# A change to a kernel

A Trainium2 kernel in Tile for eight cores. Each change is traced through the code before it is run; then its result is given, and at the end why.

## The reference

~~~python
import numpy as np
import jax
import jax.numpy as jnp
def _softmax(x, axis=-1):
    return jax.nn.softmax(x, axis=axis)
def _gelu(x):
    return jax.nn.gelu(x, approximate=True)
def _silu(x):
    return jax.nn.silu(x)
def _sigmoid(x):
    return jax.nn.sigmoid(x)
def _layernorm(x, axis=-1, eps=1e-5):
    m = jnp.mean(x, axis=axis, keepdims=True)
    v = jnp.var(x, axis=axis, keepdims=True)
    return (x - m) / jnp.sqrt(v + eps)
def _scatter_add(tgt, idx, src, axis=0):
    return tgt.at[idx].add(src)
def _segment_sum(src, seg, n):
    return jax.ops.segment_sum(src, seg, n)
kernel_name = 'mk_conv_preact_d1_conv_nchw256_20b66c'
def setup_float32(seed: int = 0):
    np.random.seed(seed)
    _w = jnp.asarray
    def _rec_inputs():
        import jax
        import jax.numpy as jnp
        _gk = jax.random.key(0)
        x = -2.928e-05 + 0.1 * jax.random.normal(jax.random.fold_in(_gk, 1), (4, 256, 64, 64), jnp.float32)
        return x
    x = _rec_inputs()
    def _L0_conv_setup():
        import jax, jax.numpy as jnp
        import numpy as np
        B, C, H, W = (4, 256, 64, 64)
        CI = C // 2
        EPS = 1e-05
        key = jax.random.key(0)
        ks = jax.random.split(key, 3)
        return {'x': jax.random.normal(ks[0], (B, C, H, W), dtype=jnp.float32) * 0.1, 'g_w': jax.random.normal(ks[1], (CI, C), dtype=jnp.float32) * 0.05, 'g_b': jnp.zeros((CI,), dtype=jnp.float32), 'W_w': jax.random.normal(ks[2], (C, CI), dtype=jnp.float32) * 0.05, 'W_b': jnp.zeros((C,), dtype=jnp.float32), 'gamma': jnp.ones((C,), dtype=jnp.float32), 'beta': jnp.zeros((C,), dtype=jnp.float32)}
    _L0_conv_all = _L0_conv_setup()
    _L0_conv_in = {k: v for k, v in _L0_conv_all.items() if k in ('g_w', 'g_b', 'W_w', 'W_b', 'gamma', 'beta', )}
    del _L0_conv_all
    return {
        "x": x,
        "L0_conv_g_w": _L0_conv_in["g_w"],
        "L0_conv_g_b": _L0_conv_in["g_b"],
        "L0_conv_W_w": _L0_conv_in["W_w"],
        "L0_conv_W_b": _L0_conv_in["W_b"],
        "L0_conv_gamma": _L0_conv_in["gamma"],
        "L0_conv_beta": _L0_conv_in["beta"],
    }
def reference_float32(x, L0_conv_g_w, L0_conv_g_b, L0_conv_W_w, L0_conv_W_b, L0_conv_gamma, L0_conv_beta):
    import jax
    import jax.numpy as jnp
    def _L0_conv_ref(x, g_w, g_b, W_w, W_b, gamma, beta):
        import jax, jax.numpy as jnp
        import numpy as np
        B, C, H, W = (4, 256, 64, 64)
        CI = C // 2
        EPS = 1e-05
        b, c, h, w = x.shape
        n = h * w
        ci = g_w.shape[0]
        g_x = jnp.einsum('oc,bchw->bohw', g_w, x) + g_b[None, :, None, None]
        g_x = g_x.reshape(b, ci, n).transpose(0, 2, 1)
        theta = x.reshape(b, c, n).transpose(0, 2, 1)
        phi = x.reshape(b, c, n)
        f = jnp.einsum('bnc,bcm->bnm', theta, phi)
        attn = jax.nn.softmax(f, axis=-1)
        y = jnp.einsum('bnm,bmc->bnc', attn, g_x)
        y = y.transpose(0, 2, 1).reshape(b, ci, h, w)
        wy = jnp.einsum('oc,bchw->bohw', W_w, y) + W_b[None, :, None, None]
        mean = wy.mean(axis=(0, 2, 3))
        var = wy.var(axis=(0, 2, 3))
        wy = (wy - mean[None, :, None, None]) * jax.lax.rsqrt(var[None, :, None, None] + EPS)
        wy = wy * gamma[None, :, None, None] + beta[None, :, None, None]
        return wy + x
    def _gn(v, G=32, eps=1e-5):
        B_, C_, H_, W_ = v.shape
        g = v.reshape(B_, G, C_ // G, H_, W_)
        m = jnp.mean(g, axis=(2, 3, 4), keepdims=True)
        s = jnp.var(g, axis=(2, 3, 4), keepdims=True)
        return ((g - m) / jnp.sqrt(s + eps)).reshape(v.shape)
    def _ln_c(v, eps=1e-6):
        m = jnp.mean(v, axis=1, keepdims=True)
        s = jnp.var(v, axis=1, keepdims=True)
        return (v - m) / jnp.sqrt(s + eps)
    def _ln_t(v, eps=1e-5):
        m = jnp.mean(v, axis=-1, keepdims=True)
        s = jnp.var(v, axis=-1, keepdims=True)
        return (v - m) / jnp.sqrt(s + eps)
    def _to_tokens(v):
        B_, C_, H_, W_ = v.shape
        return v.reshape(B_, C_, H_ * W_).transpose(0, 2, 1)
    def _from_tokens(t, like):
        B_, C_, H_, W_ = like.shape
        return t.transpose(0, 2, 1).reshape(B_, C_, H_, W_)
    x = x + _L0_conv_ref(_gn(x), L0_conv_g_w, L0_conv_g_b, L0_conv_W_w, L0_conv_W_b, L0_conv_gamma, L0_conv_beta)
    return x
_drawn_inputs = setup_float32
def setup_float32(seed=0):
    import zlib
    import numpy as np
    out = dict(_drawn_inputs(seed))
    spreads = {'L0_conv_g_b': (0.0, 0.1),
     'L0_conv_W_b': (0.0, 0.1),
     'L0_conv_gamma': (1.0, 0.2),
     'L0_conv_beta': (0.0, 0.1)}
    factors = {}
    for name, (base, spread) in spreads.items():
        noise = np.random.default_rng([zlib.crc32(name.encode()), seed]).standard_normal(out[name].shape)
        drawn = base * np.exp(spread * noise) if base else spread * noise
        out[name] = jnp.asarray(drawn.astype(out[name].dtype))
    for name, factor in factors.items():
        out[name] = (out[name] * factor).astype(out[name].dtype)
    return out
def setup_inputs():
    return {k: jnp.asarray(v).astype(jnp.bfloat16) for k, v in setup_float32(0).items()}
def reference(**inputs):
    out = reference_float32(**{k: v.astype(jnp.float32) for k, v in inputs.items()})
    return jax.tree.map(lambda v: v.astype(jnp.bfloat16), out)
~~~

## The kernel

This version passes the check below.

~~~python
import numpy as np
import concourse.bass as bass
from concourse import mybir
from concourse.libnrt import get_dma_mask_from_physical, logical_to_physical_core_id, PhysicalAddress
F32 = mybir.dt.float32
BF = mybir.dt.bfloat16
AF = mybir.ActivationFunctionType
ALU = mybir.AluOpType
AX = mybir.AxisListType
PS = bass.MemoryType.PSUM
POOL = mybir.EngineType.Pool
NP = 4096
NTOT = 4 * NP
S_SH, T_SH, N_MID = 46.0, -34.0, 256.0
N_LO, N_HI = 156.0, 386.0
HALF = 0.5 + 2.0 ** -8
CROSS = {0: (4, 6), 1: (5, 7), 2: (4, 6), 3: (5, 7)}
def input_shard_spec():
    return {}
def kernel(tc, ins, outs):
    nc = tc.nc
    x, out = ins["x"], outs[0]
    xv = x.rearrange("b (h p) y w -> p b h (y w)", p=128)
    ov = out.rearrange("b (h p) y w -> p b h (y w)", p=128)
    with tc.tile_pool(name="keep", bufs=1) as kp, tc.tile_pool(name="wk", bufs=2) as wk, \
            tc.tile_pool(name="sm", bufs=4) as sm, \
            tc.tile_pool(name="pf", bufs=2, space=PS) as pf, \
            tc.tile_pool(name="pa", bufs=4, space=PS) as pa:
        def ftile():
            return pf.tile([128, 1024], F32, name="f", tag="f")
        def atile():
            return pa.tile([128, 512], F32, name="acc", tag="acc")
        pid = nc.partition_id()
        batch = pid // 2
        half = pid % 2
        nhalf = (pid + 1) % 2
        xs = kp.tile([128, 2, NP], BF, name="xs")
        chunks = [(0, 512), (512, 512), (1024, 512), (1536, 256), (1792, 256)]
        for c0, w in chunks:
            nc.sync.dma_start(out=xs[:, :, c0:c0 + w], in_=xv[:, bass.ds(batch, 1), :, bass.ds(half * 2048 + c0, w)])
        gwr = kp.tile([128, 256], BF, name="gwr")
        nc.sync.dma_start(out=gwr[:], in_=ins["L0_conv_g_w"][:, :])
        wwr = kp.tile([128, 2, 128], BF, name="wwr")
        nc.sync.dma_start(out=wwr[:], in_=ins["L0_conv_W_w"].rearrange("(h p) c -> p h c", p=128))
        gb2 = kp.tile([128, 2, 2], BF, name="gb2")
        nc.sync.dma_start(out=gb2[:, 0, :], in_=ins["L0_conv_gamma"].rearrange("(h p) -> p h", p=128))
        nc.sync.dma_start(out=gb2[:, 1, :], in_=ins["L0_conv_beta"].rearrange("(h p) -> p h", p=128))
        xr = kp.tile([128, 2, 2, NP], BF, name="xr")
        xr3k = kp.tile([128, 2048], BF, name="xr3k")
        cs = kp.tile([128, 2, 128], F32, name="cs")
        nc.gpsimd.memset(cs[:, 0], 0.0625)
        nc.gpsimd.memset(cs[:, 1], 1.0)
        cgv = cs[:, 0].rearrange("p (j i) -> p j i", i=8)
        nc.gpsimd.affine_select(cgv, cgv, pattern=[[-8, 16], [0, 8]], compare_op=ALU.is_ge, fill=0.0, base=0, channel_multiplier=1)
        nc.gpsimd.affine_select(cgv, cgv, pattern=[[8, 16], [0, 8]], compare_op=ALU.is_ge, fill=0.0, base=7, channel_multiplier=-1)
        cg = kp.tile([128, 128], BF, name="cg")
        nc.gpsimd.tensor_scalar(cg[:], cs[:, 0], 2.0, None, op0=ALU.mult)
        nc.gpsimd.affine_select(cs[:, 1], cs[:, 1], pattern=[[-1, 128]], compare_op=ALU.is_equal, fill=0.0, base=0, channel_multiplier=1)
        idb = kp.tile([128, 128], BF, name="idb")
        nc.gpsimd.tensor_copy(idb[:], cs[:, 1])
        mhalf = kp.tile([128, 128], BF, name="mhalf")
        nc.gpsimd.memset(mhalf[:], -HALF)
        eps = kp.tile([128, 1], F32, name="eps")
        nc.vector.memset(eps[:], 1e-5)
        oneb = kp.tile([128, 1], BF, name="oneb")
        nc.vector.memset(oneb[:], 1.0)
        mh = kp.tile([128, 8], F32, name="mh")
        nc.vector.memset(mh[:], -0.5)
        wbias = kp.tile([128, 1], F32, name="wbias")
        nc.vector.memset(wbias[:], T_SH - N_MID / 2)
        st = kp.tile([128, 5, 6], F32, name="st")
        sa = kp.tile([128, 6], F32, name="sa")
        nc.vector.memset(sa[:, 5:6], 1e-5)
        p1s = atile()
        warm = ftile()
        def keep_warm(n):
            for _ in range(n):
                nc.tensor.matmul(warm[:, 0:512], cg[:], xs[:, 1, 0:512], start=True, stop=True)
        mv = kp.tile([128, 2, 3], F32, name="mv")
        bm = kp.tile([128, 2], F32, name="bm")
        gwT = kp.tile([128, 2, 128], BF, name="gwT")
        WT = kp.tile([128, 2, 128], BF, name="WT")
        mvall = kp.tile([128, 8, 6], F32, name="mvall")
        nc.gpsimd.memset(mvall[:], 0.0)
        with tc.manual_schedule(engines={mybir.EngineType.PE}):
            for i, (c0, w) in enumerate(chunks):
                nc.vector.bn_stats(st[:, i, :], xs[:, 0, c0:c0 + w])
                junk = wk.tile([128, 512], BF, name="junk", tag="T", bufs=9)
                nc.scalar.activation(junk[:, :w], xs[:, 1, c0:c0 + w], AF.Square, scale=2048.0 ** -0.5, accum_out=sa[:, i:i + 1])
                for c in range(c0, c0 + w, 256):
                    nc.tensor.matmul(p1s[:, 0:256], cg[:], xs[:, 1, c:c + 256], start=(c == 0), stop=(c == 1792))
            junk = wk.tile([128, 512], BF, name="junk", tag="T", bufs=9)
            nc.scalar.activation(junk[:, 0:256], p1s[:, 0:256], AF.Identity, scale=1.0 / 2048, accum_out=mv[:, 1, 0:1])
            nc.vector.bn_aggr(bm[:], st[:].rearrange("p k s -> p (k s)"))
            nc.vector.tensor_reduce(mv[:, 1, 2:3], sa[:], axis=AX.X, op=ALU.add)
            nc.vector.tensor_copy(mv[:, 0, 0:1], bm[:, 0:1])
            nc.vector.tensor_scalar(bm[:, 1:2], bm[:, 1:2], 1e-5, None, op0=ALU.add)
            nc.vector.tensor_scalar(mv[:, :, 1], mv[:, :, 0], -1.0, None, op0=ALU.mult)
            mv_ins = nc.vector.scalar_tensor_tensor(mv[:, 0, 2:3], bm[:, 0:1], bm[:, 0:1], bm[:, 1:2], op0=ALU.mult, op1=ALU.add)
            with tc.issue_after(mv_ins.ins):
                nc.vector.memset(xs[:, 0, 2048::512], 0.0)
            for h in range(2):
                pt = atile()
                ptb = pt[:].bitcast(BF)
                nc.tensor.transpose(ptb[:, :128], gwr[:, h * 128:(h + 1) * 128], idb[:])
                nc.tensor.transpose(ptb[:, 128:256], wwr[:, h, :], idb[:])
                nc.scalar.copy(gwT[:, h, :], ptb[:, :128])
                nc.scalar.copy(WT[:, h, :], ptb[:, 128:256])
            keep_warm(6)
            with tc.collective(replica_groups=[list(range(8))], shared_outs=[mvall[:]], sems=1) as cc:
                cc.remote_dma_broadcast_einops(mvall[:], mv[:].rearrange("p h s -> p (h s)"), remote_sem=cc.sems[0], repeat="R p f -> S p R f")
                cc.wait_inc(cc.sems[0], 16, acquire=[mvall[:]], expected_ns=2000)
            pg = atile()
            for t in range(2):
                nc.tensor.matmul(pg[:, 0:6], cs[:, 0], mvall[:, bass.ds(batch * 2 + t, 1), :].rearrange("p b s -> p (b s)"), start=(t == 0), stop=(t == 1))
            keep_warm(6)
        ab = kp.tile([128, 2, 2], F32, name="ab")
        va = kp.tile([128, 2], F32, name="va")
        nms = kp.tile([128, 2, 2], F32, name="nms")
        nm = nms[:, :, 0]
        pgo = pg[:, 0:6].rearrange("p (h s) -> p h s", h=2)
        nc.vector.tensor_copy(nms[:], pgo[:, :, 1:3])
        for h in range(2):
            nc.vector.scalar_tensor_tensor(va[:, h:h + 1], pgo[:, h, 0:1], nm[:, h:h + 1], nms[:, h, 1:2], op0=ALU.mult, op1=ALU.add)
        nc.gpsimd.tensor_tensor(ab[:, 0, :], va[:], mh[:, 0:2], ALU.pow)
        ab_ins = nc.vector.tensor_tensor(ab[:, 1, :], nm, ab[:, 0, :], ALU.mult)
        for k, (c_even, c_odd) in enumerate(((2048, 512), (2560, 0), (3072, 1536), (3584, 1024))):
            tc.keep_in_program_order(nc.sync.dma_start(
                out=xs[:, :, 2048 + k * 512:2560 + k * 512],
                in_=xv[:, bass.ds(batch, 1), :, bass.ds(nhalf * (c_even - c_odd) + c_odd, 512)]))
        for h in range(2):
            tc.keep_in_program_order(nc.sync.dma_start(out=xr[:, 0, h, :], in_=xv[:, 1, h, :]))
        loads = [(1, h, 0) for h in range(2)]
        for h in range(2):
            tc.keep_in_program_order(nc.sync.dma_start(out=xr[:, 1, h, 2048:4096], in_=xv[:, 2, h, 2048:4096]))
        UP = kp.tile([128, 16384], BF, name="UP")
        u = UP[:, 0:8192].rearrange("p (h n) -> p h n", h=2)
        phr = UP[:, 8192:12288].bitcast(F32)
        nn = kp.tile([128, 16], F32, name="nn")
        wcol = kp.tile([128, 16], F32, name="wcol")
        gk = kp.tile([128, 32, 132], BF, name="gk")
        gkf = gk[:].rearrange("p k c -> p (k c)").bitcast(F32).rearrange("p (k c) -> p k c", c=66)
        rbv = gkf[:, :, 65]
        nc.gpsimd.memset(gk[:, 0:16, 129:130], 0.0)
        def prelude(g):
            u2 = xr[:, 1, :, :]
            if g == 0:
                for k in range(2):
                    sl = slice(k * 512, (k + 1) * 512)
                    for h in range(2):
                        nc.vector.tensor_scalar(u[:, h, sl], xs[:, h, sl], nm[:, h:h + 1], ab[:, 0, h:h + 1], op0=ALU.add, op1=ALU.mult)
                    for h in range(2):
                        if h == 0 and k == 1:
                            nc.vector.tensor_tensor(u2[:, h, sl], u[:, h, sl], u[:, h, sl], ALU.mult)
                        else:
                            nc.scalar.activation(u2[:, h, sl], xs[:, h, sl], AF.Square, scale=ab[:, 0, h:h + 1], bias=ab[:, 1, h:h + 1])
                return
            sl = slice(g * 1024, (g + 1) * 1024)
            for h in range(2):
                tc.keep_in_program_order(nc.gpsimd.tensor_scalar(u[:, h, sl], xs[:, h, sl], nm[:, h:h + 1], ab[:, 0, h:h + 1], op0=ALU.add, op1=ALU.mult))
            if g == 1:
                for h in range(2):
                    tc.keep_in_program_order(nc.gpsimd.tensor_tensor(u2[:, h, sl], u[:, h, sl], u[:, h, sl], ALU.mult))
                tc.keep_in_program_order(nc.gpsimd.tensor_tensor(u2[:, 0, sl], u2[:, 0, sl], u2[:, 1, sl], ALU.add))
        def halves(g):
            return (0, 1) if g == 0 else (0,)
        def norms(g, ks=(0, 8)):
            u2 = xr[:, 1, :, g * 1024:(g + 1) * 1024]
            pn = atile()
            for k in range(*ks):
                for h in halves(g):
                    nc.tensor.matmul(pn[:, k:k + 1], u2[:, h, k * 128:(k + 1) * 128], oneb[:], start=(h == 0), stop=(h == halves(g)[-1]))
            return slice(g * 8 + ks[0], g * 8 + ks[1]), pn[:, ks[0]:ks[1]]
        def biases(ts, pn):
            nc.vector.tensor_scalar(rbv[:, ts], pn, -HALF, S_SH, op0=ALU.mult, op1=ALU.add)
        def weights(ts, pn):
            nc.vector.tensor_scalar(nn[:, ts], pn, N_HI, None, op0=ALU.min)
            nc.scalar.activation(wcol[:, ts], nn[:, ts], AF.Exp, bias=wbias[:], scale=HALF)
        def shift(g, k):
            u2 = xr[:, 1, :, g * 1024:(g + 1) * 1024]
            f = atile()
            for h in halves(g):
                nc.tensor.matmul(f[:], mhalf[:], u2[:, h, k * 512:(k + 1) * 512], start=(h == 0), stop=(h == halves(g)[-1]))
            return f
        def copyshift(g, k, f):
            nc.scalar.copy(phr[:, g * 1024 + k * 512:g * 1024 + (k + 1) * 512], f[:])
        def values(t4):
            f = atile()
            for k in range(4):
                for h in range(2):
                    nc.tensor.matmul(f[:, k * 128:(k + 1) * 128], u[:, h, (t4 + k) * 128:(t4 + k + 1) * 128], gwT[:, h, :], start=(h == 0), stop=(h == 1))
            return f
        def weighted(t4, f):
            w = wcol[:, t4:t4 + 4].unsqueeze(2)
            nc.vector.tensor_tensor(gk[:, t4:t4 + 4, 0:128], f[:].rearrange("p (k c) -> p k c", k=4), w.broadcast_to([128, 4, 128]), ALU.mult)
            nc.vector.tensor_copy(gk[:, t4:t4 + 4, 128:129], w)
        for g in range(2):
            prelude(g)
        psend = kp.tile([128, 12, 129], F32, name="psend")
        PLACE = {4: 0, 5: 4, 6: 8, 7: 0}
        precv = kp.tile([128, 16, 129], F32, name="precv")
        yT = kp.tile([128, 4, 512], BF, name="yT")
        ws = kp.tile([128, 62], F32, name="ws")
        wsr = ws[:, 0:60].rearrange("p (h k s) -> p h k s", h=2, s=6)
        wsall = kp.tile([128, 8, 62], F32, name="wsall")
        T = {}
        def qkdiag(j, keys, low, hooks=None):
            e = wk.tile([128, 10, 128], BF, name="e", tag="e3" if j == 3 else "e", bufs=1 if j == 3 else 8)
            t = wk.tile([128, 10, 128], BF, name="T", bufs=9)
            base = (0, 4, 7, 9)
            for tt in range(2):
                f = ftile()
                fs = wk.tile([128, 2, 512], F32, name="fs", tag="fs")
                for i in range(2):
                    k0 = j * 512 + (tt * 2 + i) * 128
                    for h in range(2):
                        nc.tensor.matmul(f[:, i * 512 + (tt * 2 + i) * 128:(i + 1) * 512], u[:, h, k0:k0 + 128], u[:, h, k0:(j + 1) * 512],
                                         start=(h == 0), stop=(h == 1))
                if hooks is not None and tt == 0:
                    yield
                for i in range(2):
                    r = tt * 2 + i
                    k0, c0 = j * 512 + r * 128, r * 128
                    fr = f[:, i * 512 + c0:(i + 1) * 512]
                    nc.vector.tensor_tensor(fs[:, i, c0:], fr, phr[:, k0:(j + 1) * 512], ALU.add)
                    if hooks is not None and r in hooks:
                        hooks[r]()
                    nc.scalar.activation(e[:, base[r]:base[r] + 4 - r, :].rearrange("p c n -> p (c n)"), fs[:, i, c0:], AF.Exp, bias=rbv[:, j * 4 + r:j * 4 + r + 1])
                    keys.append((j * 4 + r, lambda q, r=r: e[:, base[r] + q - r, :], tuple(range(r, 4))))
                if tt == 1:
                    nc.sync.dma_start_transpose(out=t[:, 0:9], in_=e[:, 0:9].rearrange("p c n -> p (c n)"))
                yield
            for c in range(1, 4):
                low.append((j * 4 + c, lambda q, c=c: t[:, base[q] + c - q, :], tuple(range(c))))
        def qkb(j, b, keys):
            cj = slice(j * 512, (j + 1) * 512)
            e = wk.tile([128, 4, 512], BF, name="e", bufs=8)
            for tt in range(2):
                f = ftile()
                for i in range(2):
                    k0 = b * 512 + (tt * 2 + i) * 128
                    for h in range(2):
                        nc.tensor.matmul(f[:, i * 512:(i + 1) * 512], u[:, h, k0:k0 + 128], u[:, h, cj], start=(h == 0), stop=(h == 1))
                fs = wk.tile([128, 2, 512], F32, name="fs", tag="fs")
                nc.vector.tensor_tensor(fs[:], f[:].rearrange("p (i n) -> p i n", i=2),
                                        phr[:, cj].unsqueeze(1).broadcast_to([128, 2, 512]), ALU.add)
                for i in range(2):
                    kt = b * 4 + tt * 2 + i
                    nc.scalar.activation(e[:, tt * 2 + i, :], fs[:, i, :], AF.Exp, bias=rbv[:, kt:kt + 1])
                if tt == 0:
                    yield
            t = wk.tile([128, 4, 4, 128], BF, name="T", bufs=9)
            nc.sync.dma_start_transpose(out=t[:].rearrange("p q c r -> p (q c) r"), in_=e[:].rearrange("p t n -> p (t n)"))
            T[(j, b)] = t
            keys += [(b * 4 + t_, lambda q, e=e, t_=t_: e[:, t_, q * 128:(q + 1) * 128], (0, 1, 2, 3)) for t_ in range(4)]
            if (j, b) in ((0, 2), (0, 3)):
                lb, lh, lk = loads.pop(0)
                lsl = slice(lk * 2048, (lk + 1) * 2048)
                tc.keep_in_program_order(nc.sync.dma_start(out=xr[:, lb, lh, lsl], in_=xv[:, lb + 1, lh, lsl]))
            yield
        def mix(gen, *work):
            mm = [w for ws_ in work for w in ws_]
            for n in (len(mm) // 2, len(mm)):
                next(gen)
                while mm and n > 0:
                    mm.pop(0)()
                    n -= 1
            for w in mm:
                w()
            for _ in gen:
                pass
        def tkeys(j, only=None):
            keys = []
            for (a, b), t in T.items():
                if b == j and only in (None, a):
                    keys += [(a * 4 + c, lambda q, t=t, c=c: t[:, q, c, :], (0, 1, 2, 3)) for c in range(4)]
            return keys
        def av(keys, acc, first, last, qs=(0, 1, 2, 3)):
            mm = [(kt, q, lhs) for kt, lhs, kq in keys for q in kq if q in qs]
            calls = []
            for n, (kt, q, lhs) in enumerate(mm):
                start = first and all(m[1] // 2 != q // 2 for m in mm[:n])
                stop = last and all(m[1] // 2 != q // 2 for m in mm[n + 1:])
                calls.append(lambda kt=kt, q=q, lhs=lhs, start=start, stop=stop: nc.tensor.matmul(
                    acc[q // 2][:, (q % 2) * 256:(q % 2) * 256 + 129], lhs(q), gk[:, kt, :129], start=start, stop=stop))
            return calls
        def run(calls):
            for c in calls:
                c()
        def aview(a):
            return a[:].rearrange("p (q c) -> p q c", q=2)[:, :, 0:129]
        stat_no = [0]
        def clamp(q):
            nc.vector.tensor_scalar(precv[:, q, 128:129], precv[:, q, 128:129], 1e-37, None, op0=ALU.max)
        def reciprocals(j, n=4, q0=0):
            rd = sm.tile([128, 4, 1], F32, name="rd")
            tc.keep_in_program_order(nc.vector.reciprocal(rd[:, :n], precv[:, j * 4 + q0:j * 4 + q0 + n, 128:129]))
            return rd
        def divide(j, rd, n=4, q0=0, dve=0):
            z = precv[:, j * 4 + q0:j * 4 + q0 + n, :]
            y = wk.tile([128, 4, 128], BF, name="y", bufs=3)
            if dve:
                nc.vector.tensor_tensor(y[:, :dve], z[:, :dve, 0:128], rd[:, :dve].broadcast_to([128, dve, 128]), ALU.mult)
            for q in range(dve, n):
                nc.scalar.activation(y[:, q, :], z[:, q, 0:128], AF.Copy, scale=rd[:, q, :])
            return y
        def project(j, y, n=4, q0=0, tile=atile):
            f = tile()
            fb = f[:].bitcast(BF)
            for q in range(n):
                nc.tensor.transpose(fb[:, q * 128:(q + 1) * 128], y[:, q, :], idb[:])
            yt = yT[:, j, q0 * 128:(q0 + n) * 128]
            nc.scalar.copy(yt, fb[:, 0:n * 128])
        def products(j, n=4, q0=0):
            f = ftile() if n > 2 else atile()
            w = 512 if n > 2 else 256
            fh = [f[:, h * w:h * w + n * 128] for h in range(2)]
            for h in range(2):
                nc.tensor.matmul(fh[h], WT[:, h, :], yT[:, j, q0 * 128:(q0 + n) * 128], start=True, stop=True)
            stat_no[0] += 1
            return stat_no[0] - 1, fh
        def stats(p, hs=(0, 1)):
            for h in hs:
                nc.vector.bn_stats(wsr[:, h, p[0], :], p[1][h])
        yall = UP[:].rearrange("p (s r n) -> p s r n", s=4, r=8)
        def arms():
            for arm in tc.SwitchCoreId([POOL], n=128):
                log = arm.logical
                base = log - log % 8
                def to(r):
                    me = logical_to_physical_core_id(log, 0)
                    ph = logical_to_physical_core_id(base + r, 0)
                    pa_ = PhysicalAddress.from_phys(ph)
                    mask = 0xFFFF if ph == me else get_dma_mask_from_physical(me, ph)
                    return dict(pid=pa_.pnc, routing_id=pa_.rid, dma_engine_mask=mask)
                n0 = 0
                for r in range(8):
                    a_, b_ = logical_to_physical_core_id(base + r, 0), logical_to_physical_core_id(base, 0)
                    n0 += 16 if a_ == b_ else bin(get_dma_mask_from_physical(a_, b_)).count("1")
                yield log % 8, to, n0
        PEO = mybir.EngineType.PE
        yp = kp.tile([128, 12, 129], F32, name="yp")
        def new():
            return [atile(), atile()]
        def send(j, acc):
            for i in range(2):
                last = nc.vector.tensor_copy(psend[:, PLACE[j] + 2 * i:PLACE[j] + 2 * i + 2, :], aview(acc[i]))
            return last
        def keep(j, acc):
            for i in range(2):
                nc.scalar.copy(yp[:, j * 4 + 2 * i:j * 4 + 2 * i + 2, :], aview(acc[i]))
        def add(j, acc):
            for i in range(2):
                q = slice(j * 4 + 2 * i, j * 4 + 2 * i + 2)
                nc.vector.tensor_tensor(yp[:, q, :], aview(acc[i]), yp[:, q, :], ALU.add)
        def merge(j):
            q = slice(j * 4, j * 4 + 4)
            nc.vector.tensor_tensor(precv[:, q, :], precv[:, q, :], yp[:, q, :], ALU.add)
        K = {(j, b): [] for j in range(4) for b in list(range(j, 4)) + list(CROSS[j])}
        L = {j: [] for j in range(4)}
        def blk(j, b):
            return qkdiag(j, K[j, j], L[j]) if b == j else qkb(j, b, K[j, b])
        def exchange(c0):
            with tc.collective(replica_groups=[list(range(8))], shared_outs=[precv[:, c0 * 4:c0 * 4 + 8]], sems=1, alternate_barrier_sems=True) as cc:
                (r_ex,) = cc.sems
                for rank, to, n0 in arms():
                    for i in range(2):
                        d, q = (c0 + (i ^ (rank % 2))) * 4, PLACE[4 + c0 + i]
                        cc.remote_dma(precv[:, d:d + 4, :], psend[:, q:q + 4, :], remote_sem=r_ex, **to(rank ^ 1))
                    cc.wait_inc(r_ex, 32, acquire=[precv[:, c0 * 4:c0 * 4 + 8]], expected_ns=3500)
        with tc.manual_schedule(engines={PEO, mybir.EngineType.DVE, mybir.EngineType.Activation}):
            g00 = qkdiag(0, K[0, 0], L[0], hooks={1: lambda: weights(*pn0)})
            next(g00)
            sh0 = shift(0, 0)
            pn0 = norms(0, (0, 4))
            nc.vector.tensor_copy(phr[:, 0:256], sh0[:, 0:256])
            nc.scalar.copy(phr[:, 256:512], sh0[:, 256:512])
            biases(*pn0)
            for _ in g00:
                pass
            pn1 = norms(0, (4, 8))
            biases(*pn1)
            weights(*pn1)
            weighted(0, values(0))
            g01 = blk(0, 1)
            sh1 = shift(0, 1)
            copyshift(0, 1, sh1)
            next(g01)
            next(g01)
            weighted(4, values(4))
            acc0 = new()
            mix(blk(1, 1), av(K[0, 0], acc0, True, False))
        with tc.manual_schedule(engines={PEO}):
            gbf = kp.tile([128, 2, 2], F32, name="gbf")
            tc.keep_in_program_order(nc.gpsimd.tensor_copy(gbf[:], gb2[:]))
            pn2 = norms(1)
            biases(*pn2)
            weights(*pn2)
            for k in range(2):
                copyshift(1, k, shift(1, k))
            mix(blk(0, 2), av(K[0, 1], acc0, False, False))
            for t4 in (8, 12):
                weighted(t4, values(t4))
            nc.vector.tensor_reduce(ws[:, 60:61], rbv[:, 0:16], axis=AX.X, op=ALU.min)
            nc.vector.tensor_reduce(ws[:, 61:62], rbv[:, 0:16], axis=AX.X, op=ALU.max)
            mix(blk(0, 3), av(L[0], acc0, False, False))
            for g in (2, 3):
                prelude(g)
            with tc.collective(replica_groups=[list(range(8))], shared_outs=[gk[:, 16:32]], sems=1, alternate_barrier_sems=True) as cc:
                (r_g,) = cc.sems
                for rank, to, n0 in arms():
                    for i in range(4):
                        d = 16 + 4 * (i ^ (1 - rank % 2))
                        cc.remote_dma(gkf[:, d:d + 4, :], gkf[:, 4 * i:4 * i + 4, :], remote_sem=r_g, **to(rank ^ 1))
                    cc.wait_inc(r_g, 64, acquire=[gk[:, 16:32]], expected_ns=3500)
            mix(blk(1, 2), av(K[0, 2], acc0, False, False))
            mix(blk(1, 3), av(K[0, 3], acc0, False, True))
            keep(0, acc0)
            pga = atile()
            for t in range(2):
                nc.tensor.matmul(pga[:, 0:24].rearrange("p (b s) -> p b s", s=6), cs[:, 0], mvall[:].rearrange("p (b t) s -> p b t s", t=2)[:, :, t, :],
                                 start=(t == 0), stop=(t == 1))
            gst = kp.tile([128, 4, 2, 3], F32, name="gst")
            aball = kp.tile([128, 4, 4], F32, name="aball")
            A1 = kp.tile([128, 4, 2], F32, name="A1")
            B1 = kp.tile([128, 4, 2], F32, name="B1")
            nc.scalar.copy(gst[:].rearrange("p b h s -> p (b h s)"), pga[:, 0:24])
            nc.vector.tensor_tensor(A1[:], gst[:, :, :, 0], gst[:, :, :, 1], ALU.mult)
            nc.vector.tensor_tensor(A1[:], A1[:], gst[:, :, :, 2], ALU.add)
            nc.gpsimd.tensor_tensor(aball[:, :, 0:2], A1[:], mh[:].rearrange("p (b h) -> p b h", h=2), ALU.pow)
            nc.vector.tensor_tensor(aball[:, :, 2:4], gst[:, :, :, 1], aball[:, :, 0:2], ALU.mult)
            nc.vector.tensor_tensor(B1[:], aball[:, :, 2:4], gbf[:, 1, :].unsqueeze(1).broadcast_to([128, 4, 2]), ALU.add)
            nc.gpsimd.tensor_scalar(A1[:], aball[:, :, 0:2], 1.0, None, op0=ALU.add)
            tiles = [(b, gg, h) for g0 in range(2) for b in range(4) for gg in (g0, g0 + 2) for h in range(2)]
            raw3 = [UP[:, 12288:14336], UP[:, 14336:16384], xr3k[:]]
            xr3 = [None, None, xr3k[:]]
            def res(b, gg, h):
                sl = slice(gg * 1024, (gg + 1) * 1024)
                if b == 3:
                    return xr3[2 * h + gg // 2][:, gg % 2 * 1024:gg % 2 * 1024 + 1024]
                return xs[:, h, sl] if b == 0 else xr[:, b - 1, h, sl]
            def residual1(b, gg, h):
                r = x_ = res(b, gg, h)
                if b == 3:
                    x_ = raw3[2 * h + gg // 2][:, gg % 2 * 1024:gg % 2 * 1024 + 1024]
                return nc.gpsimd.tensor_scalar(r, x_, A1[:, b, h:h + 1], B1[:, b, h:h + 1], op0=ALU.mult, op1=ALU.add)
            def residual(b, ks=range(4)):
                for _, gg, h in [t for t in tiles if t[0] == b and 2 * t[2] + t[1] // 2 in ks]:
                    tc.keep_in_program_order(residual1(b, gg, h))
            acc1 = new()
            mix(blk(2, 2), av(K[1, 1], acc1, True, False), av(tkeys(1, 0), acc1, False, False))
            mix(blk(2, 3), av(K[1, 2], acc1, False, False), av(L[1], acc1, False, False))
            residual(0)
            for i in range(3):
                tc.keep_in_program_order(nc.sync.dma_start(out=raw3[i], in_=xv[:, 3, i // 2, i % 2 * 2048:i % 2 * 2048 + 2048]))
            mix(blk(3, 3), av(K[1, 3], acc1, False, True))
            keep(1, acc1)
            acc2 = new()
            mix(blk(0, 4), av(K[2, 2], acc2, True, False), av(L[2], acc2, False, False))
            mix(blk(2, 4), av(K[2, 3], acc2, False, False), av(tkeys(2, 0), acc2, False, False))
            residual(1)
            mix(blk(1, 5), av(tkeys(2, 1), acc2, False, True))
            keep(2, acc2)
            acc4 = new()
            mix(blk(3, 5), av(tkeys(4, 0), acc4, True, False))
            residual(2)
            residual(3, (2,))
            mix(blk(0, 6), av(tkeys(4, 2), acc4, False, True))
            send(4, acc4)
            acc5 = new()
            mix(blk(2, 6), av(tkeys(5, 1), acc5, True, False))
            mix(blk(1, 7), av(tkeys(5, 3), acc5, False, True))
            send(5, acc5)
        exchange(0)
        with tc.manual_schedule(engines={PEO}):
            accb = new()
            mix(blk(3, 7), av(K[0, 4], accb, True, False), av(K[0, 6], accb, False, True))
            add(0, accb)
            acc6 = new()
            run(av(tkeys(6, 0), acc6, True, False))
            run(av(tkeys(6, 2), acc6, False, True))
            send(6, acc6)
            raw3.append(wk.tile([128, 2048], BF, name="xr3", tag="e", bufs=8))
            tc.keep_in_program_order(nc.sync.dma_start(out=raw3[3][:], in_=xv[:, 3, 1, 2048:4096]))
            xr3.append(raw3[3])
            for i in range(2):
                xr3[i] = wk.tile([128, 2048], BF, name="xr3", tag="fs")
            residual(3, (0, 1))
        tc.keep_in_program_order(nc.gpsimd.memset(wsall[:], 0.0))
        with tc.manual_schedule(engines={PEO}):
            sdum = sm.tile([128, 1], F32, name="sdum")
            nc.scalar.activation(sdum[:], K[3, 7][3][1](3)[:, 0:1], AF.Sqrt)
            acc1 = new()
            run(av(K[1, 5], acc1, True, False))
            run(av(K[1, 7], acc1, False, True))
            add(1, acc1)
            clamp(slice(0, 8))
            merge(0)
            rd0 = reciprocals(0)
            y0 = divide(0, rd0, dve=4)
            merge(1)
            rd1 = reciprocals(1)
            y1 = divide(1, rd1)
            accb = new()
            run(av(K[2, 4], accb, True, False))
            run(av(K[2, 6], accb, False, True))
            add(2, accb)
            acc7 = new()
            run(av(tkeys(7, 1), acc7, True, False))
            acc3 = new()
            own3 = [K[3, 3], tkeys(3, 0), tkeys(3, 1), tkeys(3, 2), L[3], K[3, 5], K[3, 7]]
            c01 = [c for i, k in enumerate(own3) for c in av(k, acc3, i == 0, i == 6, qs=(0, 1))]
            c23 = [c for i, k in enumerate(own3) for c in av(k, acc3, i == 0, i == 6, qs=(2, 3))]
            run(c01[:24])
            run(av(tkeys(7, 3), acc7, False, True))
            send(7, acc7)
            project(0, y0, tile=ftile)
            run(c01[24:36])
            p0 = products(0)
            project(1, y1)
            stats(p0)
            run(c01[36:])
            p1_ = products(1)
        exchange(2)
        residual(3, (3,))
        with tc.manual_schedule(engines={PEO, mybir.EngineType.DVE, mybir.EngineType.Activation}):
            def total(q0, part):
                q = slice(q0, q0 + part.shape[1])
                nc.vector.tensor_tensor(precv[:, q, :], part, precv[:, q, :], ALU.add)
            clamp(slice(8, 16))
            merge(2)
            rd2 = reciprocals(2)
            y2 = divide(2, rd2, dve=4)
            total(12, aview(acc3[0]))
            rd3a = reciprocals(3, 2, 0)
            stats(p1_)
            run(c23[:26])
            project(2, y2)
            y3a = divide(3, rd3a, 2, 0)
            run(c23[26:40])
            p2 = products(2)
            stats(p2, (0,))
            run(c23[40:])
            project(3, y3a, 2, 0)
            total(14, aview(acc3[1]))
            rd3b = reciprocals(3, 2, 2)
            p3a = products(3, 2, 0)
            y3b = divide(3, rd3b, 2, 2, dve=1)
            project(3, y3b, 2, 2)
            stats(p2, (1,))
            stats(p3a)
            stats(products(3, 2, 2))
            warm = ftile()
            keep_warm(8)
        with tc.collective(replica_groups=[list(range(8))], shared_outs=[UP[:], wsall[:]], sems=3, alternate_barrier_sems=True) as cc:
            r_a, r_y, r_m = cc.sems
            for rank, to, n0 in arms():
                for j in range(4):
                    if j == 3:
                        cc.remote_dma(wsall[:, rank, :], ws[:], remote_sem=r_m, **to(0))
                    cc.remote_dma(yall[:, j, rank, :], yT[:, j, :], remote_sem=r_y if j > 1 else r_a, **to(0))
                if rank == 0:
                    cc.wait_inc(r_a, 2 * n0, acquire=[UP[:, 0:8192]], expected_ns=1000)
                    cc.wait_inc(r_m, n0, acquire=[wsall[:]], expected_ns=1500)
                    cc.wait_inc(r_y, 2 * n0, acquire=[UP[:, 8192:16384]], expected_ns=3000)
        SRC = {0: (0, 0), 1: (0, 1), 2: (1, 0), 3: (1, 1)}
        KIND = "HDHCBPBCPBCBPBCBPBCBPBCBPBCBCBCB"
        with tc.If(pid == 0):
            mw = kp.tile([128, 2, 2], F32, name="mw")
            sd = kp.tile([128, 2], F32, name="sd")
            sc = kp.tile([128, 2], F32, name="sc")
            dg = gwr[:].rearrange("p (h c) -> p h c", h=2)
            tb = kp.tile([128, 2], F32, name="tb")
            Ws = kp.tile([128, 2, 128], BF, name="Ws")
            ok = kp.tile([128, 3], F32, name="ok")
            okb = kp.tile([128, 1], BF, name="okb")
            oki = kp.tile([1, 1], mybir.dt.int32, name="oki")
            def coefficients():
                nc.scalar.activation(sd[:], mw[:, :, 1], AF.Sqrt, bias=eps[:])
                nc.vector.scalar_tensor_tensor(tb[:], mw[:, :, 0], -1.0, gbf[:, 0, :], op0=ALU.mult, op1=ALU.mult)
                nc.vector.reciprocal(sd[:], sd[:])
                nc.vector.tensor_tensor(sc[:], sd[:], gbf[:, 0, :], ALU.mult)
                nc.vector.tensor_tensor(tb[:], sd[:], tb[:], ALU.mult)
                for h in range(2):
                    nc.vector.tensor_scalar(dg[:, h, :], idb[:], sc[:, h:h + 1], None, op0=ALU.mult)
                p1 = atile()
                for h in range(2):
                    nc.tensor.matmul(p1[:, h * 128:(h + 1) * 128], wwr[:, h, :], dg[:, h, :], start=True, stop=True)
                return p1
            def scaled(p1):
                nc.scalar.copy(Ws[:], p1[:, 0:256].rearrange("p (h c) -> p h c", h=2))
            with tc.manual_schedule(engines={PEO, mybir.EngineType.DVE, mybir.EngineType.Activation, mybir.EngineType.Pool, mybir.EngineType.SP}):
                for h in range(2):
                    nc.vector.bn_aggr(mw[:, h, :], wsall[:, :, h * 30:(h + 1) * 30])
                first = []
                for b, gg, h in tiles[:3]:
                    f = ftile() if len(first) < 2 else None
                    fk = [f[:, 0:512], f[:, 512:1024]] if f is not None else [atile()[:], atile()[:]]
                    for k in range(2):
                        nc.tensor.matmul(fk[k], WT[:, h, :], yall[:, SRC[gg][1] * 2 + k, 2 * b + SRC[gg][0], :], start=True, stop=True)
                    first.append(fk)
                warm = atile()
                keep_warm(5)
                p1 = coefficients()
                os = {}
                def half(n, k, act):
                    b, gg, h = tiles[n]
                    if n not in os:
                        os[n] = wk.tile([128, 1024], BF, name="o", tag="T", bufs=9)
                    o = os[n][:, k * 512:(k + 1) * 512]
                    if act:
                        nc.scalar.activation(o, first[n][k], AF.Identity, bias=tb[:, h:h + 1], scale=sc[:, h:h + 1])
                    else:
                        nc.vector.tensor_scalar(o, first[n][k], sc[:, h:h + 1], tb[:, h:h + 1], op0=ALU.mult, op1=ALU.add)
                def addhalf(n, k, eng):
                    b, gg, h = tiles[n]
                    o = os[n][:, k * 512:(k + 1) * 512]
                    eng.tensor_tensor(o, o, res(b, gg, h)[:, k * 512:(k + 1) * 512], ALU.add)
                    nc.sync.dma_start(out=ov[:, b, h, gg * 1024 + k * 512:gg * 1024 + (k + 1) * 512], in_=o)
                half(0, 0, True)
                half(1, 0, False)
                addhalf(1, 0, nc.vector)
                addhalf(0, 0, nc.gpsimd)
                half(0, 1, True)
                scaled(p1)
                half(1, 1, False)
                half(2, 0, True)
                addhalf(0, 1, nc.vector)
                addhalf(1, 1, nc.vector)
                addhalf(2, 0, nc.vector)
                half(2, 1, True)
                addhalf(2, 1, nc.vector)
                late, stores, fs_ = [], [], {}
                def product(n):
                    b, gg, h = tiles[n]
                    rr, part = SRC[gg]
                    r = res(b, gg, h)
                    ys = [yall[:, part * 2 + k, 2 * b + rr, :] for k in range(2)]
                    if KIND[n] == "B":
                        fs_[n] = [atile()[:] for k in range(2)]
                        for k in range(2):
                            nc.tensor.matmul(fs_[n][k], Ws[:, h, :], ys[k], start=True, stop=True)
                        return
                    f = ftile()
                    for k in range(2):
                        k5 = slice(k * 512, (k + 1) * 512)
                        if KIND[n] == "C":
                            nc.tensor.matmul(f[:, k5], idb[:], r[:, k5], start=True, stop=False)
                        nc.tensor.matmul(f[:, k5], (Ws if KIND[n] == "C" else WT)[:, h, :], ys[k], start=(KIND[n] != "C"), stop=True)
                    fs_[n] = f[:]
                def flush(n):
                    for d in [d for d in late if d[0] <= n]:
                        d[1]()
                        late.remove(d)
                    for d in sorted(stores, key=lambda t: t[0]):
                        if d[0] <= n:
                            nc.sync.dma_start(out=d[1], in_=d[2])
                            stores.remove(d)
                for n, (b, gg, h) in enumerate(tiles):
                    if n < 3:
                        continue
                    r = res(b, gg, h)
                    o = wk.tile([128, 1024], BF, name="o", tag="T", bufs=9)
                    kind = KIND[n]
                    dst = ov[:, b, h, gg * 1024:(gg + 1) * 1024]
                    if n == 16:
                        nc.vector.tensor_reduce(ok[:, 0:1], wsall[:, :, 60], axis=AX.X, op=ALU.min)
                        nc.vector.tensor_reduce(ok[:, 1:2], wsall[:, :, 61], axis=AX.X, op=ALU.max)
                        nc.gpsimd.tensor_scalar(ok[:, 0:1], ok[:, 0:1], S_SH - HALF * N_HI, None, op0=ALU.is_ge)
                        nc.gpsimd.tensor_scalar(ok[:, 1:2], ok[:, 1:2], S_SH - HALF * N_LO, None, op0=ALU.is_le)
                        nc.gpsimd.tensor_tensor(okb[:], ok[:, 0:1], ok[:, 1:2], ALU.mult)
                    if kind != "B" and 3 < n < 31 and KIND[n + 1] == "B":
                        product(n + 1)
                    if n not in fs_:
                        product(n)
                    f = fs_.pop(n)
                    if kind == "B":
                        for k in range(2):
                            k5 = slice(k * 512, (k + 1) * 512)
                            nc.vector.scalar_tensor_tensor(o[:, k5], f[k], tb[:, h:h + 1], r[:, k5], op0=ALU.add, op1=ALU.add)
                            if n in (4, 6, 31):
                                nc.sync.dma_start(out=dst[:, k5], in_=o[:, k5])
                        if n in (4, 6):
                            continue
                    else:
                        nc.scalar.activation(o[:], f, AF.Identity, bias=tb[:, h:h + 1], scale=1.0 if kind == "C" else sc[:, h:h + 1])
                        if kind == "P":
                            nc.gpsimd.tensor_tensor(o[:], o[:], r, ALU.add)
                        elif kind == "A":
                            late.append((n + 1, lambda o=o, r=r: nc.vector.tensor_tensor(o[:], o[:], r, ALU.add)))
                    if n < 31:
                        stores.append((n + {"P": 5, "A": 1}.get(kind, 0), dst, o[:]))
                    flush(n if n < 30 else 99)
                pk = atile()
                nc.tensor.matmul(pk[0:1, 0:1], okb[:], oneb[:], start=True, stop=True)
                nc.scalar.copy(oki[:], pk[0:1, 0:1])
            n_ok = nc.values_load(oki[0:1, 0:1], min_val=0, max_val=128)
            with tc.If(n_ok < 128):
                xf, uf = xs, xr[:, 0]
                yf = UP[:].rearrange("p (b n) -> p b n", b=4)
                nc.vector.memset(gk[:, :, 128:129], 1.0)
                for b in range(4):
                    nc.sync.dma_start(out=xf[:], in_=xv[:, b])
                    for h in range(2):
                        nc.vector.tensor_scalar(uf[:, h, :], xf[:, h, :], aball[:, b, h:h + 1], aball[:, b, 2 + h:3 + h], op0=ALU.mult, op1=ALU.add)
                    for t in range(32):
                        f = atile()
                        for h in range(2):
                            nc.tensor.matmul(f[:, 0:128], uf[:, h, t * 128:(t + 1) * 128], gwT[:, h, :], start=(h == 0), stop=(h == 1))
                        nc.vector.tensor_copy(gk[:, t, 0:128], f[:, 0:128])
                    with tc.For_i(0, 32, 1) as i:
                        uq = [uf[:, h, bass.ds(i * 128, 128)] for h in range(2)]
                        mx = sm.tile([128, 9], F32, name="mx", bufs=2)
                        for c in range(8):
                            f = ftile()
                            for h in range(2):
                                nc.tensor.matmul(f[:, 0:512], uq[h], uf[:, h, c * 512:(c + 1) * 512], start=(h == 0), stop=(h == 1))
                            nc.vector.tensor_reduce(mx[:, c:c + 1], f[:, 0:512], axis=AX.X, op=ALU.max)
                        nc.vector.tensor_reduce(mx[:, 8:9], mx[:, 0:8], axis=AX.X, op=ALU.max)
                        nc.vector.tensor_scalar(mx[:, 8:9], mx[:, 8:9], -1.0, None, op0=ALU.mult)
                        ya = atile()
                        for c in range(8):
                            f = ftile()
                            for h in range(2):
                                nc.tensor.matmul(f[:, 0:512], uq[h], uf[:, h, c * 512:(c + 1) * 512], start=(h == 0), stop=(h == 1))
                            e = wk.tile([128, 2, 512], BF, name="ef", tag="T", bufs=9)
                            nc.scalar.activation(e[:, 0, :], f[:, 0:512], AF.Exp, bias=mx[:, 8:9])
                            pt = atile()
                            for t in range(4):
                                nc.tensor.transpose(pt[:].bitcast(BF)[:, t * 128:(t + 1) * 128], e[:, 0, t * 128:(t + 1) * 128], idb[:])
                            nc.vector.tensor_copy(e[:, 1, :], pt[:].bitcast(BF)[:, 0:512])
                            for t in range(4):
                                nc.tensor.matmul(ya[:, 0:129], e[:, 1, t * 128:(t + 1) * 128], gk[:, c * 4 + t, 0:129], start=(c + t == 0), stop=(c == 7 and t == 3))
                        rd = sm.tile([128, 4, 1], F32, name="rd")
                        nc.vector.reciprocal(rd[:, 0], ya[:, 128:129])
                        y = wk.tile([128, 4, 128], BF, name="y", bufs=3)
                        nc.vector.tensor_scalar(y[:, 0], ya[:, 0:128], rd[:, 0], None, op0=ALU.mult)
                        pt = atile()
                        nc.tensor.transpose(pt[:].bitcast(BF)[:, 0:128], y[:, 0], idb[:])
                        nc.vector.tensor_copy(yf[:, b, bass.ds(i * 128, 128)], pt[:].bitcast(BF)[:, 0:128])
                sf = wk.tile([128, 2, 32, 6], F32, name="sf", bufs=1)
                for c in range(32):
                    f = ftile()
                    for h in range(2):
                        nc.tensor.matmul(f[:, h * 512:(h + 1) * 512], WT[:, h, :], yf[:, c // 8, (c % 8) * 512:(c % 8 + 1) * 512], start=True, stop=True)
                        nc.vector.bn_stats(sf[:, h, c, :], f[:, h * 512:(h + 1) * 512])
                for h in range(2):
                    nc.vector.bn_aggr(mw[:, h, :], sf[:, h].rearrange("p c s -> p (c s)"))
                scaled(coefficients())
                for b in range(4):
                    nc.sync.dma_start(out=xf[:], in_=xv[:, b])
                    for gg in range(4):
                        for h in range(2):
                            sl = slice(gg * 1024, (gg + 1) * 1024)
                            nc.vector.tensor_scalar(xf[:, h, sl], xf[:, h, sl], A1[:, b, h:h + 1], B1[:, b, h:h + 1], op0=ALU.mult, op1=ALU.add)
                            o = wk.tile([128, 1024], BF, name="o", tag="T", bufs=9)
                            for k in range(2):
                                k5 = slice(gg * 1024 + k * 512, gg * 1024 + (k + 1) * 512)
                                f = atile()
                                nc.tensor.matmul(f[:], Ws[:, h, :], yf[:, b, k5], start=True, stop=True)
                                nc.vector.scalar_tensor_tensor(o[:, k * 512:(k + 1) * 512], f[:], tb[:, h:h + 1], xf[:, h, k5], op0=ALU.add, op1=ALU.add)
                            nc.sync.dma_start(out=ov[:, b, h, sl], in_=o[:])
~~~

## The check

Each version is built for the chip and then run in the instruction-level simulator with its race detector on. The run must end, and the outputs must be finite and agree with the reference within bounds. A version can fail by a data race, a semaphore race, a deadlock, NaN or inf, wrong values, a read of memory that it has not written, or a refusal by the build. The simulator fills memory that was never written with NaN and refuses most reads of bytes that still belong to an earlier tile. Tile gives a tile its slot at its first write; tiles of one tag take their slots in the order in which the code first writes them, while other ready work may be reordered; a deadlock over slots is found when the kernel is built.

## Change 1, to the kernel above

~~~diff
--- before.py
+++ after.py
@@ -204,7 +204,7 @@
         wsr = ws[:, 0:60].rearrange("p (h k s) -> p h k s", h=2, s=6)
         wsall = kp.tile([128, 8, 62], F32, name="wsall")
         T = {}
-        def qkdiag(j, keys, low, hooks=None):
+        def qkdiag(j, keys, low, early=False):
             e = wk.tile([128, 10, 128], BF, name="e", tag="e3" if j == 3 else "e", bufs=1 if j == 3 else 8)
             t = wk.tile([128, 10, 128], BF, name="T", bufs=9)
             base = (0, 4, 7, 9)
@@ -216,15 +216,13 @@
                     for h in range(2):
                         nc.tensor.matmul(f[:, i * 512 + (tt * 2 + i) * 128:(i + 1) * 512], u[:, h, k0:k0 + 128], u[:, h, k0:(j + 1) * 512],
                                          start=(h == 0), stop=(h == 1))
-                if hooks is not None and tt == 0:
+                if early and tt == 0:
                     yield
                 for i in range(2):
                     r = tt * 2 + i
                     k0, c0 = j * 512 + r * 128, r * 128
                     fr = f[:, i * 512 + c0:(i + 1) * 512]
                     nc.vector.tensor_tensor(fs[:, i, c0:], fr, phr[:, k0:(j + 1) * 512], ALU.add)
-                    if hooks is not None and r in hooks:
-                        hooks[r]()
                     nc.scalar.activation(e[:, base[r]:base[r] + 4 - r, :].rearrange("p c n -> p (c n)"), fs[:, i, c0:], AF.Exp, bias=rbv[:, j * 4 + r:j * 4 + r + 1])
                     keys.append((j * 4 + r, lambda q, r=r: e[:, base[r] + q - r, :], tuple(range(r, 4))))
                 if tt == 1:
@@ -253,7 +251,7 @@
             nc.sync.dma_start_transpose(out=t[:].rearrange("p q c r -> p (q c) r"), in_=e[:].rearrange("p t n -> p (t n)"))
             T[(j, b)] = t
             keys += [(b * 4 + t_, lambda q, e=e, t_=t_: e[:, t_, q * 128:(q + 1) * 128], (0, 1, 2, 3)) for t_ in range(4)]
-            if (j, b) in ((0, 2), (0, 3)):
+            if (j, b) in ((1, 2), (1, 3)):
                 lb, lh, lk = loads.pop(0)
                 lsl = slice(lk * 2048, (lk + 1) * 2048)
                 tc.keep_in_program_order(nc.sync.dma_start(out=xr[:, lb, lh, lsl], in_=xv[:, lb + 1, lh, lsl]))
@@ -369,13 +367,13 @@
                         cc.remote_dma(precv[:, d:d + 4, :], psend[:, q:q + 4, :], remote_sem=r_ex, **to(rank ^ 1))
                     cc.wait_inc(r_ex, 32, acquire=[precv[:, c0 * 4:c0 * 4 + 8]], expected_ns=3500)
         with tc.manual_schedule(engines={PEO, mybir.EngineType.DVE, mybir.EngineType.Activation}):
-            g00 = qkdiag(0, K[0, 0], L[0], hooks={1: lambda: weights(*pn0)})
+            g00 = qkdiag(0, K[0, 0], L[0], early=True)
             next(g00)
             sh0 = shift(0, 0)
             pn0 = norms(0, (0, 4))
-            nc.vector.tensor_copy(phr[:, 0:256], sh0[:, 0:256])
-            nc.scalar.copy(phr[:, 256:512], sh0[:, 256:512])
+            copyshift(0, 0, sh0)
             biases(*pn0)
+            weights(*pn0)
             for _ in g00:
                 pass
             pn1 = norms(0, (4, 8))
@@ -396,14 +394,14 @@
             pn2 = norms(1)
             biases(*pn2)
             weights(*pn2)
-            for k in range(2):
-                copyshift(1, k, shift(1, k))
             mix(blk(0, 2), av(K[0, 1], acc0, False, False))
             for t4 in (8, 12):
                 weighted(t4, values(t4))
             nc.vector.tensor_reduce(ws[:, 60:61], rbv[:, 0:16], axis=AX.X, op=ALU.min)
             nc.vector.tensor_reduce(ws[:, 61:62], rbv[:, 0:16], axis=AX.X, op=ALU.max)
             mix(blk(0, 3), av(L[0], acc0, False, False))
+            for k in range(2):
+                copyshift(1, k, shift(1, k))
             for g in (2, 3):
                 prelude(g)
             with tc.collective(replica_groups=[list(range(8))], shared_outs=[gk[:, 16:32]], sems=1, alternate_barrier_sems=True) as cc:
~~~

### Trace

1. The hunks, in order.
- `qkdiag` signature: `hooks=None` becomes `early=False`. It is a Python flag and touches no buffer.
- `qkdiag` body: the yield after the first two score rows now depends on `early`, and the hook call between the DVE add and the ACT Exp is gone. Touched: the place of `weights(*pn0)`, that is `nn`, `wcol` and the PSUM tile of `pn0`.
- `qkb`: the two loads of `xr[:, 1, h, 0:2048]` move from blocks (0,2),(0,3) to (1,2),(1,3).
- First scheduled section: the call uses `early=True`; the split copy (DVE for columns 0:256, ACT for 256:512) becomes `copyshift(0, 0, sh0)`; `weights(*pn0)` follows `biases(*pn0)`.
- Second section: both `copyshift(1, k, shift(1, k))` move from before `blk(0, 2)` to after the mix of `blk(0, 3)`. Touched: two `acc` slots and `phr[:, 1024:2048]`.

2. Generator protocol. Only `g00` passes `early=True`; `blk` calls `qkdiag(j, K[j, j], L[j])`, so `early` is False there. With it, `g00` yields three times: after the matmuls of tt=0, after tt=0, after tt=1. `next(g00)` takes the first, and `for _ in g00` drains the rest. For the `blk` calls inside `mix`, two `next` calls meet exactly two yields, so no StopIteration arises. No reference to `hooks` remains in the printed code, and `early` is a parameter of the same function. This closes.

3. `pn0` in the new place. `pn0 = norms(0, (0, 4))` runs after `shift(0, 0)` and before `biases` and `weights`. The tuple is `(slice(0, 4), pn[:, 0:4])`. `weights` writes `nn[:, 0:4]` on DVE, then ACT writes `wcol[:, 0:4]` with bias `wbias`, which was set by memset near the top. `wcol` is first read in `weighted(0, values(0))`, which comes after `weights(*pn1)`. Nothing reads columns 0:4 before they are written.

4. Could the in-order queues of PE, DVE and ACT form a cycle in the first section? PE order: score rows 0 and 1 into `f`, shift (2 matmuls into an `acc` tile), norms (8 matmuls), rows 2 and 3, norms (4,8), values. DVE order: biases, min into `nn`, add for row 0, add for row 1. ACT order: copy to `phr[:, 0:512]`, Exp for `wcol`, Exp for row 0.
The ACT copy waits on the PE shift only. The ACT `wcol` Exp waits on the DVE min, which waits on the norms. The DVE add of row 0 waits on the `f` matmuls and the ACT copy. The ACT Exp of row 0 waits on that add and on `rbv` from biases. Every edge points to an earlier item, so there is no cycle.

5. Does the single copy cover what was written in two halves? `copyshift(0, 0, f)` writes `phr[:, 0:512]` from `f[:]`, 512 fp32, one whole bank of 2 KiB. The first read is row 0, `phr[:, 0:512]`; row 3 reads `phr[:, 384:512]`. The extent matches. ACT may read PSUM and write fp32 to SBUF. One engine now reads that bank where two did, so this removes a possible pair rather than adding one.

6. `acc` slots in the first section. The tag has four. The preceding tiles `p1s`, two `pt` and `pg` end with their reads before or beside the statistics code. Then come `sh0`, `pn0`, `pn1`, `values(0)`, `sh1`, `values(4)`, and `acc0` with two. `pn0` is last read by its min, which now comes before any score add; its slot frees earlier than with the hook in row 1. Slot pressure falls, and no waiter gains a dependency on a later instruction.

7. The moved shift: does any block before it read `phr[:, 1024:2048]`? `qkb(j, b)` reads `phr[:, cj]` with cj = j*512 to (j+1)*512, and `qkdiag(j)` reads inside the same columns. Blocks (0,2) and (0,3) read 0:512. Blocks (1,2) and (1,3) read 512:1024, written by `copyshift(0, 1, sh1)` in the first section. The first j=2 block is `blk(2, 2)`, which reads 1024:1536 and comes after the collective and after `keep(0, acc0)`. The first j=3 block is `blk(3, 3)`. The moved copies, 1024:1536 and 1536:2048, precede both in program order, so Tile tracks the read after the write. Closed.

8. Is the moved shift's input intact? `shift(1, k)` reads `u2 = xr[:, 1, :, 1024:2048]`, with `halves(1)` = (0,), so h=0 only. Those bytes are the squares from `prelude(1)`, summed over h. The load that overwrites `xr[:, 1, 0, 0:2048]` was in block (0,2), which in the new order would have come before the shift and fed it raw x. The diff moves that load: `if (j, b) in ((1, 2), (1, 3))`. Those blocks run after the collective, and the shift runs before it. So in program order: prelude(1), norms(1), shift(1,0), shift(1,1), then the load for h=0 and the load for h=1. The load carries a write-after-read edge on the PE matmuls; `norms(1)` and the gpsimd sum of both halves precede too. The values are right.

9. Do the loads each run once, and before their reader? `loads` holds `(1, 0, 0)` and `(1, 1, 0)`. Blocks (1,2) and (1,3) each run once, in the mixes just after the collective; `CROSS[1]` = (5, 7) adds no repeat. Each pop gives lb=1, lk=0, so `xv[:, 2, h, 0:2048]`. The upper half 2048:4096 was loaded earlier. The first reader is `residual(2)`, b=2, `res` giving `xr[:, 1, h, sl]`; it follows `mix(blk(3, 5), ...)`, well after. `residual(1)` reads `xr[:, 0]`. The final tiles with b=2 read later still. Closed.

10. Can the later loads stall the SP queue into a cycle? The load is placed after the transpose of its own block and waits only on earlier PE and Pool reads of `u2`. The next kept SP loads, `raw3`, write `UP[:, 12288:16384]` and `xr3k`; `phr` is `UP[:, 8192:12288]`, so no overlap. They are independent of anything that the two loads need. No cycle. Plain loads beside a remote DMA are not the transpose case the Trainium skill (Debugging Trainium Hangs) warns of, and the transposes themselves keep their order.

11. `acc` slots in the second section. `acc0` holds two until `keep(0, acc0)`. The other two rotate over `pn2`, `values(8)`, `values(12)`, `sh(1,0)`, `sh(1,1)`, `pga`. `values(12)` needs the slot of `pn2`, freed by biases and the min. `sh(1,0)` needs `values(8)` freed by `weighted`, whose `wcol[:, 8:12]` comes from `weights(*pn2)`. None waits on a later PE instruction; DVE and ACT are not pinned here. `pga` needs a shift copied, which depends on the shift alone. `acc1` follows `keep(0)`. The orders of tags `f`, `fs`, `e` and `T` are unchanged.

12. The gk collective sends `gkf[:, 0:16]`; its writers (`biases`, `weighted` for 0 to 15) all remain before it. The two `ws` reductions read `rbv[:, 0:16]`, complete after `biases(*pn2)`. Semaphores and expected counts are untouched.

13. Weighing. No fault was found. The riskiest new access is the late `shift(1, k)` read of the scratch in `xr[:, 1, 0, 1024:2048]`, and it is closed by the moved condition `(j, b) in ((1, 2), (1, 3))`, which puts the overwrite behind it. What remains is scheduling that the printed lines do not show. The forecast is a pass.

Verdict before the run: it passes the check (chance of passing: 93 in 100).

### Result

The version passed the check.

## Why change 1 passed

A near version produced NaN or inf:

~~~text
concourse.bass_interp.WorkerFailure: Worker process crashed during simulation: 1 (exit code 1), 2 (exit code 1), 3 (exit code 1), 4 (exit code 1), 5 (exit code 1), 6 (exit code 1), 7 (exit code 1), 8 (exit code 1)
Worker 1 raised bass_rust.NonfiniteError: dt.float32@fs_1259_set:[[1024, 128], [1, 512]]_acted has 128 nonfinite elements, 0.1953125%
(The other workers' errors are in this exception's `raised`, and on stderr.)
~~~

From that version to this one:

~~~diff
--- before.py
+++ after.py
@@ -252,5 +252,5 @@
             T[(j, b)] = t
             keys += [(b * 4 + t_, lambda q, e=e, t_=t_: e[:, t_, q * 128:(q + 1) * 128], (0, 1, 2, 3)) for t_ in range(4)]
-            if (j, b) in ((0, 2), (0, 3)):
+            if (j, b) in ((1, 2), (1, 3)):
                 lb, lh, lk = loads.pop(0)
                 lsl = slice(lk * 2048, (lk + 1) * 2048)
~~~

The weak point is `xr[:, 1, 0, 1024:2048]`. It holds the summed squares of `prelude(1)` until `shift(1, k)` has read them, and one of the two loads writes raw x over it. The change moves both `copyshift(1, k, shift(1, k))` behind the mix of `blk(0, 3)`. What keeps this right is `if (j, b) in ((1, 2), (1, 3))`: those blocks come after the shifts, so the load waits for the reads. The deciding rule is from the code and the language's dependency tracking: a read gets the last write before it in program order.

The near version kept `((0, 2), (0, 3))`. The first of these pops `(1, 0, 0)`, so the shifts read raw x, properly ordered and with no race. `phr[:, 1024:2048]` is then near zero instead of about -129. In a diagonal block the score of a token with itself is its squared norm N, checked between 156 and 386. With bias 46 - 0.504·N the exponent is 46 + 0.496·N, about 123 to 237, above fp32's exp limit near 88.7.

The message agrees: 128 nonfinite of 128 × 512 (0.1953125 %) fits one per partition of a 512-wide `fs` row. That fits row 0 of a diagonal block, likely `qkdiag(2, ...)`, the first to use those columns.

The trace in hindsight. Step 8 decided it: it named the overwritten scratch, said the old load place "would have come before the shift and fed it raw x", and closed it with the moved condition. The near run confirms that.

Step 10 is too narrow: "waits only on earlier PE and Pool reads of `u2`". The load also overwrites bytes that Activation, DVE and Pool wrote; those write-after-write orders are already implied by the PE and Pool reads, so the finding stands. Step 12's list of writers is likewise incomplete: `nc.gpsimd.memset(gk[:, 0:16, 129:130], 0.0)` also writes bytes that the collective sends, and it too stands before it.

The pass settles the doubts on queue and slot cycles in steps 4, 6, 10 and 11 for the build and simulator; a chip run is not run.

To carry over. When a reader of scratch that shares bytes with a later load is moved down, find every load into those bytes and check that it still comes after the moved reader in program order; a properly ordered overwrite raises no race, only wrong or nonfinite data.
